# Moving the per-edge input loads of the GNN supertile loop from the sync queue to the scalar queue, with the last loop group unrolled

A Trainium2 kernel in raw Bass, reviewed for correctness before it was run.

## The reference

~~~python
import numpy as np
import jax
import jax.numpy as jnp
def _softmax(x, axis=-1):
    return jax.nn.softmax(x, axis=axis)
def _gelu(x):
    return jax.nn.gelu(x, approximate=True)
def _silu(x):
    return jax.nn.silu(x)
def _sigmoid(x):
    return jax.nn.sigmoid(x)
def _layernorm(x, axis=-1, eps=1e-05):
    m = jnp.mean(x, axis=axis, keepdims=True)
    v = jnp.var(x, axis=axis, keepdims=True)
    return (x - m) / jnp.sqrt(v + eps)
def _scatter_add(tgt, idx, src, axis=0):
    return tgt.at[idx].add(src)
def _segment_sum(src, seg, n):
    return jax.ops.segment_sum(src, seg, n)
kernel_name = 'mk_gnn_preln_d1_gnn_r8_f63f50'
def setup_inputs(seed: int=0):
    np.random.seed(seed)
    _w = jnp.asarray
    def _rec_inputs():
        import jax
        import jax.numpy as jnp
        _gk = jax.random.key(seed)
        x = -0.0005121 + 1.001 * jax.random.normal(jax.random.fold_in(_gk, 1), (12500, 64), jnp.float32)
        src = jax.random.randint(jax.random.fold_in(_gk, 2), (400000,), 0, 12500, jnp.int32)
        dst = jax.random.randint(jax.random.fold_in(_gk, 3), (400000,), 0, 12500, jnp.int32)
        _o = jnp.argsort(dst, stable=True)
        src = src[_o]
        dst = dst[_o]
        edge_attr_3 = 0.000669165 + 0.999965 * jax.random.normal(jax.random.fold_in(_gk, 11), (400000, 3), jnp.float32)
        return (x, src, dst, edge_attr_3)
    x, src, dst, edge_attr_3 = _rec_inputs()
    def _L0_gnn_setup():
        import jax, jax.numpy as jnp
        import numpy as np
        N, E = (6250, 100000)
        C, ED, L = (64, 3, 3)
        EPS = 1e-05
        def _layer_norm(h, g, b):
            mu = jnp.mean(h, axis=-1, keepdims=True)
            var = jnp.var(h, axis=-1, keepdims=True)
            return (h - mu) * jax.lax.rsqrt(var + EPS) * g + b
        key = jax.random.key(seed)
        ks = jax.random.split(key, 20)
        s = 0.1
        inp = {'x': jax.random.normal(ks[0], (N, C), dtype=jnp.float32), 'edge_index': jax.random.randint(ks[1], (2, E), 0, N, dtype=jnp.int64), 'edge_attr': jax.random.normal(ks[2], (E, ED), dtype=jnp.float32), 'W_node': jax.random.normal(ks[3], (L, C, C), dtype=jnp.float32) * s, 'W_e1': jax.random.normal(ks[4], (L, ED, C), dtype=jnp.float32) * s, 'b_e1': jnp.zeros((L, C), dtype=jnp.float32), 'W_e2': jax.random.normal(ks[5], (L, C, C), dtype=jnp.float32) * s, 'b_e2': jnp.zeros((L, C), dtype=jnp.float32), 'Wa1': jax.random.normal(ks[6], (L, 2 * C + ED, C), dtype=jnp.float32) * s, 'ba1': jnp.zeros((L, C), dtype=jnp.float32), 'Wa2': jax.random.normal(ks[7], (L, C, 1), dtype=jnp.float32) * s, 'ba2': jnp.zeros((L, 1), dtype=jnp.float32), 'bias': jnp.zeros((L, C), dtype=jnp.float32), 'ln_g': jnp.ones((L, C), dtype=jnp.float32), 'ln_b': jnp.zeros((L, C), dtype=jnp.float32)}
        return inp
    _L0_gnn_all = _L0_gnn_setup()
    _L0_gnn_in = {k: v for k, v in _L0_gnn_all.items() if k in ('W_node', 'W_e1', 'b_e1', 'W_e2', 'b_e2', 'Wa1', 'ba1', 'Wa2', 'ba2', 'bias', 'ln_g', 'ln_b')}
    del _L0_gnn_all
    return {'x': x, 'src': src, 'dst': dst, 'edge_attr_3': edge_attr_3, 'L0_gnn_W_node': _L0_gnn_in['W_node'], 'L0_gnn_W_e1': _L0_gnn_in['W_e1'], 'L0_gnn_b_e1': _L0_gnn_in['b_e1'], 'L0_gnn_W_e2': _L0_gnn_in['W_e2'], 'L0_gnn_b_e2': _L0_gnn_in['b_e2'], 'L0_gnn_Wa1': _L0_gnn_in['Wa1'], 'L0_gnn_ba1': _L0_gnn_in['ba1'], 'L0_gnn_Wa2': _L0_gnn_in['Wa2'], 'L0_gnn_ba2': _L0_gnn_in['ba2'], 'L0_gnn_bias': _L0_gnn_in['bias'], 'L0_gnn_ln_g': _L0_gnn_in['ln_g'], 'L0_gnn_ln_b': _L0_gnn_in['ln_b']}
def reference(x, src, dst, edge_attr_3, L0_gnn_W_node, L0_gnn_W_e1, L0_gnn_b_e1, L0_gnn_W_e2, L0_gnn_b_e2, L0_gnn_Wa1, L0_gnn_ba1, L0_gnn_Wa2, L0_gnn_ba2, L0_gnn_bias, L0_gnn_ln_g, L0_gnn_ln_b):
    import jax
    import jax.numpy as jnp
    def _L0_gnn_ref(x, edge_index, edge_attr, W_node, W_e1, b_e1, W_e2, b_e2, Wa1, ba1, Wa2, ba2, bias, ln_g, ln_b):
        import jax, jax.numpy as jnp
        import numpy as np
        N, E = (6250, 100000)
        C, ED, L = (64, 3, 3)
        EPS = 1e-05
        def _layer_norm(h, g, b):
            mu = jnp.mean(h, axis=-1, keepdims=True)
            var = jnp.var(h, axis=-1, keepdims=True)
            return (h - mu) * jax.lax.rsqrt(var + EPS) * g + b
        src = edge_index[0]
        dst = edge_index[1]
        n = x.shape[0]
        h = x
        for l in range(W_node.shape[0]):
            h_in = h
            hx = h @ W_node[l]
            ef = jax.nn.relu(edge_attr @ W_e1[l] + b_e1[l]) @ W_e2[l] + b_e2[l]
            xi = hx[dst]
            xj = hx[src]
            att_in = jnp.concatenate([xi, xj, edge_attr], axis=-1)
            a = jax.nn.sigmoid(jax.nn.relu(att_in @ Wa1[l] + ba1[l]) @ Wa2[l] + ba2[l])
            msg = a * (xj + ef)
            out = jax.ops.segment_sum(msg, dst, num_segments=n) + bias[l]
            out = _layer_norm(out, ln_g[l], ln_b[l])
            if l < W_node.shape[0] - 1:
                out = jax.nn.relu(out)
            h = out + h_in
        return h
    edge_index = jnp.stack([src, dst])
    h = jnp.maximum(_layernorm(x, axis=-1), 0.0)
    x = x + _L0_gnn_ref(h, edge_index, edge_attr_3, L0_gnn_W_node, L0_gnn_W_e1, L0_gnn_b_e1, L0_gnn_W_e2, L0_gnn_b_e2, L0_gnn_Wa1, L0_gnn_ba1, L0_gnn_Wa2, L0_gnn_ba2, L0_gnn_bias, L0_gnn_ln_g, L0_gnn_ln_b)
    return x
_drawn_inputs = setup_inputs
def setup_inputs(seed=0):
    import zlib
    import numpy as np
    out = dict(_drawn_inputs(seed))
    spreads = {'L0_gnn_b_e1': (0.0, 0.1),
     'L0_gnn_b_e2': (0.0, 0.1),
     'L0_gnn_ba1': (0.0, 0.8),
     'L0_gnn_ba2': (0.0, 0.8),
     'L0_gnn_bias': (0.0, 0.8),
     'L0_gnn_ln_g': (1.0, 0.2),
     'L0_gnn_ln_b': (0.0, 0.1)}
    factors = {'edge_attr_3': 3.251, 'L0_gnn_Wa1': 4.053, 'L0_gnn_Wa2': 4.747}
    for name, (base, spread) in spreads.items():
        noise = np.random.default_rng([zlib.crc32(name.encode()), seed]).standard_normal(out[name].shape)
        drawn = base * np.exp(spread * noise) if base else spread * noise
        out[name] = jnp.asarray(drawn.astype(out[name].dtype))
    for name, factor in factors.items():
        out[name] = (out[name] * factor).astype(out[name].dtype)
    return out
~~~

## The kernel before

This version passed the check below.

Parts that the change does not touch are left out, as marked.

~~~python
from contextlib import ExitStack
import numpy as np
import concourse.bass as bass
from concourse import mybir
F32 = mybir.dt.float32
BF16 = mybir.dt.bfloat16
I32 = mybir.dt.int32
I16 = mybir.dt.int16
ALU = mybir.AluOpType
ACT = mybir.ActivationFunctionType
AX = mybir.AxisListType
P = 128
TILES = 5
EDGES = P * TILES
WIN = 32
WIN_BITS = 5
PARTS = 3
PICK = PARTS * WIN
TERMS = 6
SLOTS = 4
AHEAD = SLOTS - 1
PAIR = 2
GB = 7
LB = 2
STRIDE = 12
SLACK = 8
LATE = 16384
EPS = 1e-5
START = SLOTS
NUMBERS = 6
PREP = 12
BEYOND_STEPS = 9
def gnn_kernel(nc, x, src_t, dst_t, dst, eattr_t, w_node, w_node_t, w_e1, b_e1, w_e2, b_e2,
               wa1, ba1, wa2, ba2, bias, ln_g, ln_b, ident, ones, window_row, part_mask, ones_bf, first_node, out):
    N, C = x.shape
    L = w_node.shape[0]
    E = dst.shape[0]
    S = E // EDGES
    ROUNDS = S // SLOTS
    T = E // P
    BLOCKS = -(-N // P)
    GROUPS = BLOCKS // GB
    LGROUPS = BLOCKS // LB
    ROWS = LB * P
    LATEST = latest(S, N)
    LOOPED = len(looped(S, N))
    NPAD = BLOCKS * P
    FULL = N // P
    REST = N - FULL * P
# ... lines 50 to 52 left out
    SP_ROWS = S // 5
    COPIES = S + AHEAD
    AFTER = list(range(LOOPED, LGROUPS))
    TURNS = [LGROUPS - len(AFTER) // 2, len(AFTER) // 2]
    A = eattr_t.shape[0]
    MSG = TILES * 3 * C
    ACC = max(NPAD, 8200 + T)
    HALF = ACC // 2
    ATTR = TERMS * A
    K = PICK + ATTR + PARTS
    BOTTOM = slice(PICK, P)
    SPLIT = 625 if (A * E // P) % 625 == 0 else A * E // P // 15
    SPLITS = A * E // P // SPLIT
    BLANK = BLOCKS // (SPLITS - 1)
    assert SPLITS * SPLIT * P == A * E and SPLITS % 2 == 1 and BLANK * (SPLITS - 1) == BLOCKS and 6 * SPLIT <= SLOTS * MSG and K <= P and PICK % 32 == 0
    ctx = ExitStack()
    with ctx:
        sb = lambda name, shape, dt=F32: ctx.enter_context(nc.sbuf_tensor(name, shape, dt))
        ps = lambda name, shape: ctx.enter_context(nc.psum_tensor(name, shape, F32))
        sem = lambda name: ctx.enter_context(nc.semaphore(name))
        dram = lambda name, shape, dt=F32: nc.dram_tensor(name, shape, dt, kind="Internal").ap()
# ... lines 74 to 185 left out
        s_acc = sem("acc_added")
        s_bd = sem("beyond_loads_landed")
        s_bg = sem("beyond_gathered")
        s_br = sem("beyond_rows_landed")
# ... lines 190 to 211 left out
"layer_constants_ready")
        block = ctx.enter_context(nc.Block())
        W_DMAS = 16 * (9 + 3 * L)
        LOADS = 16 * (2 + PARTS)
        PAIR_LOADS = 16 * (1 + PAIR + PARTS)
        IN_DMAS = 4 + SLOTS + 2 + 2 * TERMS + PARTS
        ASTEPS, BSTEPS, TSTEPS = 4, 5, 5
        LSTEPS = 5
        def done(l, s):
            return l * S + s + (START + 1)
        def freed(l, s, ring):
            return l * S + s + (START + 1 - ring)
        def uses(l, i, k):
            return l * (ROUNDS + (k == 0)) + i
        def pair_landed(l, i, k):
            p = k // PAIR
            whole = ROUNDS * PAIR_LOADS + (LOADS if p == 0 else 0)
            alone = isinstance(i, int) and i == ROUNDS
            return l * whole + i * PAIR_LOADS + (LOADS if alone else PAIR_LOADS)
        def mark(eng):
            eng.sem_inc(s_mark, 1)
        def supertiles(eng, stages, nodes=(), between=None):
            last = S - 1 + max((lag for lag, _ in stages), default=0)
            def rounds(i, first):
                for k in range(SLOTS):
                    for lag, body in stages:
                        body(i + (k - lag) // SLOTS, i * SLOTS + (k - lag), (k - lag) % SLOTS)
                    if first is not None:
                        g, r = first
                        for at, body in nodes:
                            if at == r * SLOTS + k:
                                body(g - LATEST, 0, g - LATEST, g * STRIDE - 1)
            for n in [*range(SLOTS)]:
                for lag, body in stages:
                    if n >= lag:
                        body(0, n - lag, n - lag)
            per = STRIDE // SLOTS
            plain = min(LATEST * per, ROUNDS) if nodes else ROUNDS
            with eng.Fori(1, plain) as i:
                rounds(i, None)
            if nodes and LOOPED:
                with eng.Fori(LATEST, LATEST + LOOPED) as g:
                    for r in range(per):
                        rounds(g * per + r, (g, r))
            for n in range(ROUNDS * SLOTS, last + 1):
                for lag, body in stages:
                    if n - lag < S:
                        body((n - lag) // SLOTS, n - lag, (n - lag) % SLOTS)
            if between is not None:
                between()
            turns = sorted((STRIDE * (e // 2 * 2) + at + e % 2, e, order) for e in range(len(AFTER))
                           for order, (at, _) in enumerate(nodes))
            for _, e, order in turns:
                nodes[order][1](AFTER[e], e % 2, e // 2 + (LOOPED if e % 2 == 0 else 0), S - 1)
        def first_groups(eng, *stages):
            last = GROUPS - 1 + max(lag for lag, _ in stages)
            peel = -(-max(lag for lag, _ in stages) // 2) * 2
            for n in range(peel):
                for lag, body in stages:
                    if n >= lag:
                        body(n - lag, (n - lag) // 2, (n - lag) % 2)
            with eng.Fori(peel // 2, GROUPS // 2) as q2:
                for u in range(2):
                    for lag, body in stages:
# ... lines 276 to 294 left out
        def h_group(q):
            return h[:, bass.ds(q * LB, LB), :]
        def beyond_total(eng):
            return eng.value_load(total_i[0:1, 0:1], min_val=0, max_val=S * BLOCKS * (P // WIN))
        def beyond(eng, l, body, total=None, after=None):
            mark(eng)
            if total is None:
                total = beyond_total(eng)
            with eng.If(total > 0):
                with eng.Fori(0, S) as s:
                    more = eng.value_load(more_i[0:1, bass.ds(s, 1)], min_val=0, max_val=BLOCKS * (P // WIN))
                    with eng.If(more > 0):
                        first = eng.value_load(first_i[0:1, bass.ds(s, 1)], min_val=0,
                                               max_val=S * BLOCKS * (P // WIN))
                        with eng.Fori(0, more) as v:
                            body(s, v, l * total + first + v)
                        eng.nop()
                    eng.nop()
                if after is not None:
                    after()
                eng.nop()
            eng.nop()
        def tab_view():
            return zr_ps[:, :, :].rearrange("p b (u f) -> p (b u) f", u=2)
        def zr_tile(par, j): return zr_ps[:, 2 * par + j // 4, (j % 4) * 2 * C:(j % 4 + 1) * 2 * C]
        def zr_all(par): return zr_ps[:, 2 * par:2 * par + 2, :].rearrange("p b (j f) -> p (b j) f", j=4)
        def z_part(par): return zr_all(par)[:, 0:TILES, 0:C]
        def r_part(par): return zr_all(par)[:, 0:TILES, C:2 * C]
        def dst_flat(): return acc[0:SP_ROWS, 0:5 * EDGES].bitcast(I32)
        def st_rel(): return acc[0:SP_ROWS, 3200:3200 + 5 * EDGES // 2].bitcast(I16)
        def number(r): return acc[0:SP_ROWS, 4800:4800 + NUMBERS * 5].rearrange("p (r n) -> p r n", n=5)[:, r, :]
        def numbers(): return acc[0:SP_ROWS, 4800:4800 + NUMBERS * 5].rearrange("p (r n) -> p r n", n=5)
        def st_base(): return acc[0:SP_ROWS, 4840:4845]
        def st_top(): return acc[0:SP_ROWS, 4845:4850]
        def st_first(): return acc[0:SP_ROWS, 4850:4855]
        def st_next(): return acc[0:SP_ROWS, 4855:4860]
        def off_all(): return acc[:, 5000:5000 + S]
        def number_row(r): return acc[0:1, 5640 + (r - 2) * S:5640 + (r - 1) * S]
        def dst_cols(): return acc[:, 8200:8200 + T].bitcast(I32)
        wa2_c, bias_c, g_c, b_c = (cur[:, n * C:(n + 1) * C] for n in range(4))
        ba2_c, floor_c, row_c = (cur[:, 4 * C + n:4 * C + n + 1] for n in range(3))
        @block.sync
        def _(sp):
            flat_in = eattr_t.rearrange("a e -> (a e)").rearrange("(p n) -> p n", p=P)
            flat_out = attr_d.rearrange("t (p n) -> p t n", p=P)
            sp.dma_start(dst_flat(), dst.rearrange("(p n) -> p n", p=SP_ROWS)).then_inc(s_dst, 16)
            sp.dma_start(st_first(), first_node.rearrange("(p n) -> p n", p=SP_ROWS)).then_inc(s_dst, 16)
# ... lines 342 to 347 left out
            for k in range(SLOTS):
                sp.dma_start(left[k][PICK + ATTR:K, :], ones_bf[0:PARTS, :]).then_inc(s_in, 16)
            sp.dma_start(pidx[:, :], window_row).then_inc(s_in, 16)
            def split_io(c, u, more, piece):
                sp.wait_ge(s_as_, 4 * c + 5)
                mark(sp)
                sp.dma_start(flat_out[:, :, bass.ds(c * SPLIT, SPLIT)], apart[:, u, :, :]).then_inc(s_ao[u], 16)
                if more:
                    sp.dma_start(ain[:, u, :], flat_in[:, bass.ds(c * SPLIT + 2 * SPLIT, SPLIT)]).then_inc(s_ai[u], 16)
                if piece:
                    sp.dma_start(table[bass.ds(NPAD + c * BLANK * P, BLANK * P)].rearrange("(b p) f -> p b f", p=P),
                                 zeros[:, 0:2 * C].unsqueeze(1).to_broadcast([P, BLANK, 2 * C])).then_inc(s_blank, 16)
            split_io(0, 0, True, True)
            sp.dma_start(src_all[:, 0:T], src_t).then_inc(s_src, 16)
# ... lines 362 to 364 left out
            sp.dma_start(acc[0:1, 5640:5640 + (NUMBERS - 2) * S], number_d[2:NUMBERS].rearrange("r n -> (r n)").unsqueeze(0)).then_inc(s_base_r, 16)
            split_io(1, 1, True, True)
            with sp.Fori(1, SPLITS // 2 - 1) as c2:
                for u in range(2):
                    split_io(c2 * 2 + u, u, True, True)
            split_io(SPLITS - 3, 0, True, True)
            split_io(SPLITS - 2, 1, False, True)
            split_io(SPLITS - 1, 0, False, False)
            for u in range(2):
                sp.wait_ge(s_ao[u], 16 * ((SPLITS + 1 - u) // 2) + 16)
            for u in range(2):
                sp.wait_ge(s_tw[u], GROUPS * 16 + 32)
            sp.wait_ge(s_prep, PREP)
            with sp.Fori(0, L) as l:
                for u in range(2):
                    sp.wait_ge(s_lp[u], l * TURNS[u] * 16 + 16)
                sp.wait_ge(s_acc, done(l, -1))
                mark(sp)
                attr_rows = attr_d.rearrange("t (a e) -> (t a) e", a=A)
                rel_row = rel_d.rearrange("(o s) n -> o (s n)", o=1)
                def loads(s, k, p_rows, landed):
                    width = len(p_rows) * EDGES
                    ring = slice(k * EDGES, k * EDGES + width)
                    sp.dma_start(rel_ring[:, ring], rel_row[:, bass.ds(s * EDGES, width)].to_broadcast([PICK, width])).then_inc(landed, 16)
                    for n, p_row in enumerate(p_rows):
                        sp.dma_start(right[0:PICK, k + n, 0:C], ptable[bass.ds(p_row, WIN)].rearrange("n t c -> (n t) c")).then_inc(landed, 16)
                    at = PICK
                    for parts in range(PARTS, 0, -1):
                        sp.dma_start(left_ring[at:at + parts * A, ring],
                                     attr_rows[0:parts * A, bass.ds(s * EDGES, width)]).then_inc(landed, 16)
                        at += parts * A
                def window(s, v, c):
                    node = sp.value_load(start_i[0:1, bass.ds(s, 1)], min_val=0, max_val=N + WIN)
                    sp.wait_ge(s_bs, c * BEYOND_STEPS + 1)
                    row_ = nc.s_assert_within(node + v * WIN + l * NPAD, 0, L * NPAD - WIN)
                    loads(s, 0, [row_], s_bd)
                beyond(sp, l, window)
                sp.wait_ge(s_bi, l + 1)
                mark(sp)
                round_rows = []
                def step(i, s, k):
                    alone = isinstance(i, int) and i == ROUNDS
                    if k % PAIR:
                        return
                    if k == 0:
                        _, bases = nc.values_load_multi_w_load_instructions(
                            base_i[0:1, bass.ds(s, 1 if alone else SLOTS)], engines=[mybir.EngineType.SP],
                            min_val=0, max_val=N - 1)
                        round_rows[:] = [nc.s_assert_within(base + l * NPAD, 0, L * NPAD - WIN) for base in bases]
                    width = 1 if alone else PAIR
                    sp.wait_ge(s_zr, freed(l, s + width - 1, SLOTS))
                    loads(s, k, round_rows[k:k + width], s_ld[k // PAIR])
                supertiles(sp, [(0, step)])
            for u in range(2):
                sp.wait_ge(s_out[u], 16 + 16 * TURNS[u] + (16 if (len(AFTER) - 1) % 2 == u else 0))
        @block.gpsimd
        def _(pool):
            pool.memset(wraw[:, :, :], 0.0)
            pool.memset(wn[:, :, :], 0.0)
            pool.memset(h[:, FULL, :], 0.0).then_inc(s_const, 1)
            pool.memset(src_all[:, T:], 0)
            pool.memset(zeros[:, :], 0.0)
            pool.memset(xg[:, :, :, :], 0.0)
            pool.memset(right[:, :, :], 0.0)
            pool.memset(eps_c[:, :], EPS)
            for l in range(L):
                pool.memset(every[:, l, 4 * C + 1:4 * C + 2], 0.0 if l < L - 1 else -3.0e38)
                pool.memset(every[:, l, 4 * C + 2:4 * C + 3], float(l % 2 * NPAD))
            for l in range(L + 1):
                pool.memset(table_row[:, l:l + 1], float(l % 2 * NPAD))
            pool.iota(iota_w[:, :], pattern=[[1, WIN]], base=0, channel_multiplier=0,
                      allow_small_or_imprecise_dtypes=True).then_inc(s_const, 1)
            for u in range(2):
                pool.sem_inc(s_ao[u], 16)
                pool.sem_inc(s_tw[u], 32)
            pool.sem_inc(s_as_, 1)
            def split(out_parts, whole, low, chain, n):
# ... lines 442 to 444 left out
                pool.wait_ge(chain, n + 2)
                mark(pool)
                pool.tensor_copy(out_parts(1), low).then_inc(chain, 1)
                pool.wait_ge(chain, n + 3)
                pool.tensor_tensor(out_parts(2), low, out_parts(1), ALU.subtract).then_inc(chain, 1)
            def split_chunk(c, i, u):
                pool.wait_ge(s_ai[u], 16 * i + 16)
                pool.wait_ge(s_ao[u], 16 * i + 16)
                pool.wait_ge(s_as_, 4 * c + 1)
                mark(pool)
                split(lambda t: apart[:, u, t, :], ain[:, u, :], alow[:, :], s_as_, 4 * c + 1)
            with pool.Fori(0, SPLITS // 2) as c2:
                for u in range(2):
                    split_chunk(c2 * 2 + u, c2, u)
            split_chunk(SPLITS - 1, SPLITS // 2, 0)
            pool.wait_ge(s_prep, PREP)
            mark(pool)
            pool.memset(acc[:, 0:HALF], 0.0).then_inc(s_zero, 1)
            pool.wait_ge(s_blank, 16 * (SPLITS - 1))
            for u in range(2):
                pool.wait_ge(s_ao[u], 16 * ((SPLITS + 1 - u) // 2) + 16)
            for u in range(2):
                pool.wait_ge(s_tw[u], GROUPS * 16 + 32)
            total = beyond_total(pool)
            with pool.Fori(0, L) as l:
                for u in range(2):
                    pool.wait_ge(s_lw[u], l * TURNS[u] * 16 + 16)
                mark(pool)
                def gather(k, landed, at=None):
                    at = k if at is None else at
                    for j in range(TILES):
                        pool.indirect_dma_start(
                            out=msg[k][:, j, 0:2 * C], out_offset=None, in_=table,
                            in_offset=bass.IndirectOffsetOnAxis(ap=idx[:, at, j:j + 1], axis=0)).then_inc(landed, 16)
                def window(s, v, c):
                    pool.wait_ge(s_bs, c * BEYOND_STEPS + 2)
                    mark(pool)
                    gather(0, s_bg, SLOTS)
                    pool.wait_ge(s_bg, 16 * TILES)
# ... lines 484 to 489 left out
                def step(i, s, k):
# ... lines 491 to 493 left out
                    gather(k, s_gat[k])
                supertiles(pool, [(0, step)])
        @block.scalar
        def _(act):
# ... lines 498 to 502 left out
            for t in range(TERMS):
                rows = slice(PICK + t * A, PICK + (t + 1) * A)
                act.dma_start(wraw[rows, :, 0:C], wa1[:, 2 * C:2 * C + A, :].rearrange("l a c -> a l c")).then_inc(s_in, 16)
                act.dma_start(wraw[rows, :, C:2 * C], w_e1.rearrange("l a c -> a l c")).then_inc(s_in, 16)
            for t in range(PARTS):
                row_ = PICK + ATTR + t
                act.dma_start(wraw[row_:row_ + 1, :, C:2 * C], b_e1.rearrange("(o l) c -> o l c", o=1)).then_inc(s_in, 16)
            for dst_ap, src_ap in [
                    (wnt[:, :, :], w_node_t.rearrange("l a b -> a l b")),
                    (wab[:, :, C:2 * C], wa1[:, 0:C].rearrange("l a b -> a l b")),
                    (wab[:, :, 0:C], wa1[:, C:2 * C].rearrange("l a b -> a l b")),
                    (wo[C:2 * C, :, :], w_e2.rearrange("l a b -> a l b")),
                    (every[:, :, 0:C], wa2.rearrange("l c a -> a l c").to_broadcast([P, L, C])),
                    (every[:, :, C:2 * C], bias.unsqueeze(0).to_broadcast([P, L, C])),
                    (every[:, :, 2 * C:3 * C], ln_g.unsqueeze(0).to_broadcast([P, L, C])),
                    (every[:, :, 3 * C:4 * C], ln_b.unsqueeze(0).to_broadcast([P, L, C])),
                    (ba2_all[:, :], ba2.rearrange("l a -> a l").to_broadcast([P, L]))]:
                act.dma_start(dst_ap, src_ap).then_inc(s_w, 16)
            for l in range(L):
                at = (l - 1) % L
                act.dma_start(wn[0:C, at, C:2 * C], w_node[l]).then_inc(s_w, 16)
                act.dma_start(wn[C:C + 1, at, 0:C], ba1[l:l + 1]).then_inc(s_w, 16)
                act.dma_start(wn[C:C + 1, at, C:2 * C], b_e2[l:l + 1]).then_inc(s_w, 16)
            act.wait_ge(s_fl, 10)
            act.dma_start(number_d.rearrange("r (p n) -> p r n", p=SP_ROWS), numbers()).then_inc(s_base_w, 16)
            act.dma_start(rel_d.rearrange("(p a) n -> p (a n)", p=SP_ROWS), st_rel()).then_inc(s_base_w, 16)
            act.sem_inc(s_tabs, 1)
            act.sem_inc(s_r, START)
# ... lines 531 to 540 left out
            def first_stage(q, i, u):
                act.wait_ge(s_ln0, (q + 1) * LSTEPS + 1)
                act.copy(hs[:, u, :, :], h[:, bass.ds(q * GB, GB), :]).then_inc(s_hs, 1)
            def first_rows(q, i, u):
                act.wait_ge(s_tab, q + 1)
                act.wait_ge(s_tw[u], i * 32 + 32)
                act.copy(tabs[:, u, :, :], tab_view()[:, 0:GB, 0:3 * C]).then_inc(s_tabs, 1)
            def first_store(q, i, u):
                rows = lambda t: t[bass.ds(q * (GB * P), GB * P)].rearrange("(b p) f -> p b f", p=P)
                act.wait_ge(s_pp, q * 4 + 5)
                act.dma_start(rows(table), tabs[:, u, :, 0:2 * C]).then_inc(s_tw[u], 16)
                act.dma_start(rows(ptable.rearrange("n t c -> n (t c)")),
                              pparts[:, u, :, :, :].rearrange("p b t c -> p b (t c)")).then_inc(s_tw[u], 16)
            first_groups(act, (1, first_hT), (0, first_root), (0, first_stage), (3, first_store), (2, first_rows))
            act.wait_ge(s_prep, PREP)
            act.wait_ge(s_const, 2)
            act.copy(acc[:, HALF:], zeros[:, 0:1].to_broadcast([P, ACC - HALF])).then_inc(s_zero, 1)
            act.wait_ge(s_src, 16)
            def index_rows(k, s, row):
                return act.activation(idx[:, k, :], src_all[:, bass.ds(s * TILES, TILES)], ACT.Identity, bias=row)
            def first_indices(l):
                for k in range(AHEAD):
                    index_rows(k, k, table_row[:, bass.ds(l, 1)]).then_inc(s_idx, 1)
            first_indices(0)
            with act.Fori(0, L) as l:
                act.wait_ge(s_acc, done(l, -1))
                act.wait_ge(s_cur, l + 1)
                def window(s, v, c):
                    act.wait_ge(s_bs, c * BEYOND_STEPS + 1)
                    index_rows(SLOTS, s, row_c).then_inc(s_bs, 1)
                    act.wait_ge(s_bs, c * BEYOND_STEPS + 4)
                    act.activation(msg[0][:, :, 2 * C:3 * C], r_part(0), ACT.Relu).then_inc(s_bs, 1)
                    act.wait_ge(s_bs, c * BEYOND_STEPS + 6)
                    act.activation(a[:, 0, :], logit[:, 0, :], ACT.Sigmoid, bias=ba2_c).then_inc(s_bs, 1)
                beyond(act, l, window)
                act.wait_ge(s_bi, l + 1)
                def lay_out(i, s, k):
                    act.wait_ge(s_zsum, freed(l, s, SLOTS))
                    index_rows(k, s, row_c).then_inc(s_idx, 1)
                def next_indices():
                    act.wait_ge(s_zsum, done(l, S - 1))
                    mark(act)
                    first_indices(l + 1)
                def take_r(i, s, k):
                    act.wait_ge(s_zr, done(l, s))
                    act.wait_ge(s_sc, freed(l, s, SLOTS))
                    act.activation(msg[k][:, :, 2 * C:3 * C], r_part(k % 2), ACT.Relu).then_inc(s_r, 1)
                def attention(i, s, k):
                    act.wait_ge(s_log, done(l, s))
                    act.wait_ge(s_ahot, freed(l, s, 2))
                    act.activation(a[:, k % 2, :], logit[:, k % 2, :], ACT.Sigmoid, bias=ba2_c).then_inc(s_a, 1)
                def indices(i, s, k):
                    n = k + AHEAD
                    lay_out(i + n // SLOTS, s + AHEAD, n % SLOTS)
                def stage_acc(q, u, v, s):
                    act.wait_ge(s_acc, done(l, s))
                    act.wait_ge(s_up, group_freed(l, q, u))
                    act.copy(accs[:, u, :], acc_group(q)).then_inc(s_as, 1)
                def load_x(q, u, v, s):
                    with act.If(l > L - 2):
                        act.wait_ge(s_o, q + (1 - u))
                        if isinstance(q, int) and q == LGROUPS - 1:
                            act.dma_start(xg[:, u, 0, :], x[FULL * P - P:FULL * P, :]).then_inc(s_xg[u], 16)
                            act.dma_start(xg[0:REST, u, 1, :], x[FULL * P:N, :]).then_inc(s_xg[u], 16)
                        else:
                            act.dma_start(xg[:, u, :, :], x[bass.ds(q * ROWS, ROWS)].rearrange("(b p) c -> p b c", p=P)).then_inc(s_xg[u], 16)
                    act.nop()
# ... lines 608 to 610 left out
                def stage_h(q, u, v, s):
                    with act.If(l < L - 1):
                        act.wait_ge(s_ub, (l * LGROUPS + q + 1) * BSTEPS + 1)
                        act.wait_ge(s_ltr, group_freed(l, q, u))
                        act.copy(hs[:, u, 0:LB, :], h_group(q)).then_inc(s_lhs, 1)
                    act.nop()
                def take_hT(q, u, v, s):
                    with act.If(l < L - 1):
                        act.wait_ge(s_ltr, group_done(l, q))
                        act.wait_ge(s_ltp, group_freed(l, q, u))
                        act.copy(hT[0:C, u, 0:ROWS], transpose_bank(u)).then_inc(s_lht, 1)
                    act.nop()
                def store(q, u, v, s):
                    with act.If(l < L - 1):
                        rows = lambda t, row: t[bass.ds(row, ROWS)].rearrange("(b p) f -> p b f", p=P)
                        act.wait_ge(s_lt, (l * LGROUPS + q) * TSTEPS + 2)
                        act.dma_start(rows(table, ((l + 1) & 1) * NPAD + q * ROWS), tabs[:, u, 0:LB, 0:2 * C]).then_inc(s_lw[u], 16)
                        act.wait_ge(s_lt, (l * LGROUPS + q + 1) * TSTEPS + 1)
                        act.dma_start(rows(ptable.rearrange("n t c -> n (t c)"),
                                           nc.s_assert_within(l * NPAD + (q * ROWS + NPAD), 0, L * NPAD - ROWS)),
                                      pparts[:, u, 0:LB, :, :].rearrange("p b t c -> p b (t c)")).then_inc(s_lp[u], 16)
                    act.nop()
                    with act.If(l > L - 2):
                        act.wait_ge(s_o, q + 2)
                        if isinstance(q, int) and q == LGROUPS - 1:
                            act.dma_start(out[FULL * P - P:FULL * P, :], tabs[:, u, 0, 0:C]).then_inc(s_out[u], 16)
                            act.dma_start(out[FULL * P:N, :], tabs[0:REST, u, 1, 0:C]).then_inc(s_out[u], 16)
                        else:
                            act.dma_start(out[bass.ds(q * ROWS, ROWS)].rearrange("(b p) c -> p b c", p=P),
                                          tabs[:, u, 0:LB, 0:C]).then_inc(s_out[u], 16)
                    act.nop()
                supertiles(act, [(0, take_r), (1, attention), (0, indices)],
                           [(2, stage_acc), (3, load_x), (5, root), (7, stage_h), (9, take_hT), (11, store)],
                           next_indices)
        @block.tensor
        def _(pe):
            pe.sem_inc(s_zr, START)
            pe.sem_inc(s_sc, START)
            pe.wait_ge(s_in, IN_DMAS * 16)
            for s_ in (s_up, s_ltr, s_ltp):
                pe.sem_inc(s_, 1)
            pe.wait_ge(s_w, W_DMAS)
            for l in range(L):
                t = pe.matmul(composite(l),
                              wnt[:, l, :], wab[:, l, :], start=True, stop=True)
            t.then_inc(s_comp, 1)
            pe.wait_ge(s_wn, 1)
            mark(pe)
            def first_transposes(q, i, u):
                pe.wait_ge(s_hs, q + 1)
                mark(pe)
                for j in range(GB):
                    t = pe.transpose(first_transpose_bank(u)[0:C, j // 4, (j % 4) * P:(j % 4 + 1) * P], hs[:, u, j, :], idn[:, :])
# ... lines 664 to 673 left out
            pe.wait_ge(s_prep, PREP)
            with pe.Fori(0, L) as l:
                pe.wait_ge(s_acc, done(l, -1))
                pe.wait_ge(s_wer, l + 1)
                def zr_product(par, k):
                    for j in range(TILES):
                        t = pe.matmul(zr_tile(par, j), left[k][0:K, j * P:(j + 1) * P], right[0:K, k, :],
                                      start=True, stop=True)
                    return t
# ... lines 683 to 694 left out
                def products(i, s, k):
                    pe.wait_ge(s_ld[k // PAIR], pair_landed(l, i, k))
                    pe.wait_ge(s_pick, done(l, s))
                    pe.wait_ge(s_zsum, freed(l, s, 2))
# ... lines 699 to 727 left out
        def _(dve):
# ... lines 729 to 742 left out
            dve.tensor_tensor(st_rel().rearrange("p (a n) -> p a n", n=EDGES), f3,
                              number(0).unsqueeze(2).to_broadcast([SP_ROWS, 5, EDGES]), ALU.subtract).then_inc(s_fl, 1)
            dve.wait_ge(s_in, IN_DMAS * 16)
            low = lambda t: t[BOTTOM]
# ... lines 747 to 760 left out
            dve.wait_ge(s_we, 7)
            dve.tensor_copy(wo[0:C, :, :], idn[0:C, 0:C].unsqueeze(1).to_broadcast([C, L, C])).then_inc(s_prep, 1)
            dve.wait_ge(s_const, 2)
            def squares(raw, sq, mid, stats, width, chain, n):
                dve.tensor_reduce(stats[:, 0, :], raw, axis=AX.X, op=ALU.add).then_inc(chain, 1)
                dve.wait_ge(chain, n + 1)
# ... lines 767 to 814 left out
            dve.tensor_tensor(rel_all[:, :].rearrange("p (s j) -> p s j", j=TILES),
                              dst_cols().rearrange("p (s j) -> p s j", j=TILES),
                              off_all().unsqueeze(2).to_broadcast([P, S, TILES]), ALU.subtract).then_inc(s_prep, 1)
            dve.tensor_copy(base_i[0:1, :], number_row(2)).then_inc(s_prep, 1)
            dve.tensor_copy(add_base[0:1, AHEAD:], number_row(2))
# ... lines 820 to 838 left out
            with dve.Fori(0, L) as l:
# ... lines 840 to 842 left out
                dve.tensor_copy(cur[:, :], every[:, bass.ds(l, 1), :]).then_inc(s_cur, 1)
                dve.tensor_copy(right[BOTTOM, :, :], wrow[BOTTOM, bass.ds(l, 1), :].to_broadcast([P - PICK, SLOTS, 2 * C])).then_inc(s_wer, 1)
                dve.wait_ge(s_cur, l + 1)
                def window(s, v, c):
                    node = dve.value_load(start_i[0:1, bass.ds(s, 1)], min_val=0, max_val=N + WIN)
                    at = c * BEYOND_STEPS + 1
                    dve.wait_ge(s_bs, at + 1)
                    dve.wait_ge(s_bd, (c + 1) * LOADS)
                    dve.tensor_copy(woff[:, :], start_off[:, bass.ds(s, 1)])
                    dve.drain()
# ... lines 853 to 861 left out
                    dve.tensor_tensor(hot[:, 0, :, :], iota_w[:, :].unsqueeze(1).to_broadcast([P, TILES, WIN]),
                                      drel[:, :].unsqueeze(2).to_broadcast([P, TILES, WIN]), ALU.is_equal).then_inc(s_bs, 1)
                    dve.wait_ge(s_bs, at + 4)
                    dve.wait_ge(s_br, c + 1)
                    dve.tensor_tensor(z[:, :, :], z_part(0), msg[0][:, :, 0:C], ALU.add)
# ... lines 867 to 870 left out
                    dve.tensor_reduce(logit[:, 0, :], zw[:, :, :], axis=AX.X, op=ALU.add).then_inc(s_bs, 1)
                    dve.wait_ge(s_bs, at + 6)
                    dve.tensor_tensor(ahot[:, 0, :, :], hot[:, 0, :, :],
                                      a[:, 0, :].unsqueeze(2).to_broadcast([P, TILES, WIN]), ALU.mult).then_inc(s_bs, 1)
                    dve.wait_ge(s_bs, at + 8)
                    row = nc.s_assert_within(node + v * WIN, 0, N - 1)
                    win = acc[:, bass.ds(row, WIN)]
# ... lines 878 to 880 left out
                def window_pick(i, s, k):
                    dve.wait_ge(s_ld[k // PAIR], pair_landed(l, i, k))
                    dve.tensor_scalar(left[k][0:PICK, :], rel[k][:, :], pidx[0:PICK, :], None, ALU.is_equal).then_inc(s_pick, 1)
                def z_sum(i, s, k):
                    dve.wait_ge(s_r, done(l, s))
# ... lines 886 to 901 left out
                def hot_times_a(i, s, k):
                    dve.wait_ge(s_a, done(l, s))
                    dve.wait_ge(s_hot, done(l, s))
                    dve.tensor_tensor(ahot[:, k % 2, :, :], hot[:, k % 2, :, :],
                                      a[:, k % 2, :].unsqueeze(2).to_broadcast([P, TILES, WIN]), ALU.mult).then_inc(s_ahot, 1)
                round_bases = []
                def add(i, s, k):
# ... lines 909 to 944 left out
                def results(q, u, v, s):
# ... lines 946 to 956 left out
                    with dve.If(l > L - 2):
                        dve.wait_ge(s_ub, (l * LGROUPS + q + 1) * BSTEPS + 1)
                        dve.wait_ge(s_lw[u], (L - 1) * TURNS[u] * 16 + 16)
                        dve.wait_ge(s_out[u], v * 16 + 16)
                        dve.wait_ge(s_xg[u], v * 16 + (32 if isinstance(q, int) and q == LGROUPS - 1 else 16))
                        dve.tensor_tensor(tabs[:, u, 0:LB, 0:C], h_group(q), xg[:, u, :, :], ALU.add).then_inc(s_o, 1)
                    dve.nop()
                supertiles(dve, [(0, window_pick), (1, z_sum), (1, edge_hot), (1, z_weighted), (2, hot_times_a),
                                 (1, logits), (3, add)], [(4, centre), (6, new_h), (10, results)])
def latest(supertiles, nodes):
    behind = 1
    while any(supertiles * (q + 1) * LB * P / nodes + SLACK > STRIDE * (q + behind)
              for q in looped(supertiles, nodes, behind)):
        behind += 1
    return behind
def looped(supertiles, nodes, behind=None):
    behind = behind or latest(supertiles, nodes)
    strides = (supertiles - 1) // STRIDE
    return range(max(0, min(strides - behind, -(-nodes // (LB * P)) - 1)))
def first_node(supertiles, nodes):
    behind, count = latest(supertiles, nodes), len(looped(supertiles, nodes))
    taken = np.clip(np.arange(supertiles) // STRIDE - behind + 1, 0, count)
    return (taken * LB * P).astype(np.float32)
_WEIGHTS = ["W_node", "W_e1", "b_e1", "W_e2", "b_e2", "Wa1", "ba1", "Wa2", "ba2", "bias", "ln_g", "ln_b"]
# ... lines 981 to 1007 left out
def kernel(**inputs):
# ... lines 1009 to 1012 left out
    args = [nc.dram_tensor(k, a.shape, mybir.dt.from_np(a.dtype), kind="ExternalInput").ap() for k, a in arrays.items()]
    out = nc.dram_tensor("out_dram", arrays["x_dram"].shape, F32, kind="ExternalOutput").ap()
# ... lines 1015 to 1017 left out
~~~

## The change

The change divides each supertile pair's loads between two issuing engines. SP keeps the `ptable` window rows, while ACT issues the relative-index and attribute rows through a shared `edge_loads` helper. ACT starts each layer with two pairs and then issues the pair that begins three supertiles ahead, directly after `take_r` has seen the product that frees those slots. The last node group is unrolled in Python so that supertile numbers are plain integers where the final single supertile and the end of the stream need special handling.

~~~diff
--- before.py
+++ after.py
@@ -249,11 +249,13 @@
             plain = min(LATEST * per, ROUNDS) if nodes else ROUNDS
             with eng.Fori(1, plain) as i:
                 rounds(i, None)
             if nodes and LOOPED:
-                with eng.Fori(LATEST, LATEST + LOOPED) as g:
+                with eng.Fori(LATEST, LATEST + LOOPED - 1) as g:
                     for r in range(per):
                         rounds(g * per + r, (g, r))
+                for r in range(per):
+                    rounds((LATEST + LOOPED - 1) * per + r, (LATEST + LOOPED - 1, r))
             for n in range(ROUNDS * SLOTS, last + 1):
                 for lag, body in stages:
                     if n - lag < S:
                         body((n - lag) // SLOTS, n - lag, (n - lag) % SLOTS)
@@ -313,8 +315,19 @@
                 if after is not None:
                     after()
                 eng.nop()
             eng.nop()
+        rel_row = rel_d.rearrange("(o s) n -> o (s n)", o=1)
+        attr_rows = attr_d.rearrange("t (a e) -> (t a) e", a=A)
+        def edge_loads(eng, s, k, many, landed):
+            width = many * EDGES
+            ring = slice(k * EDGES, k * EDGES + width)
+            eng.dma_start(rel_ring[:, ring], rel_row[:, bass.ds(s * EDGES, width)].to_broadcast([PICK, width])).then_inc(landed, 16)
+            at = PICK
+            for parts in range(PARTS, 0, -1):
+                eng.dma_start(left_ring[at:at + parts * A, ring],
+                              attr_rows[0:parts * A, bass.ds(s * EDGES, width)]).then_inc(landed, 16)
+                at += parts * A
         def tab_view():
             return zr_ps[:, :, :].rearrange("p b (u f) -> p (b u) f", u=2)
         def zr_tile(par, j): return zr_ps[:, 2 * par + j // 4, (j % 4) * 2 * C:(j % 4 + 1) * 2 * C]
         def zr_all(par): return zr_ps[:, 2 * par:2 * par + 2, :].rearrange("p b (j f) -> p (b j) f", j=4)
@@ -379,26 +392,16 @@
                 for u in range(2):
                     sp.wait_ge(s_lp[u], l * TURNS[u] * 16 + 16)
                 sp.wait_ge(s_acc, done(l, -1))
                 mark(sp)
-                attr_rows = attr_d.rearrange("t (a e) -> (t a) e", a=A)
-                rel_row = rel_d.rearrange("(o s) n -> o (s n)", o=1)
-                def loads(s, k, p_rows, landed):
-                    width = len(p_rows) * EDGES
-                    ring = slice(k * EDGES, k * EDGES + width)
-                    sp.dma_start(rel_ring[:, ring], rel_row[:, bass.ds(s * EDGES, width)].to_broadcast([PICK, width])).then_inc(landed, 16)
-                    for n, p_row in enumerate(p_rows):
-                        sp.dma_start(right[0:PICK, k + n, 0:C], ptable[bass.ds(p_row, WIN)].rearrange("n t c -> (n t) c")).then_inc(landed, 16)
-                    at = PICK
-                    for parts in range(PARTS, 0, -1):
-                        sp.dma_start(left_ring[at:at + parts * A, ring],
-                                     attr_rows[0:parts * A, bass.ds(s * EDGES, width)]).then_inc(landed, 16)
-                        at += parts * A
+                def load_right(k, p_row, landed):
+                    sp.dma_start(right[0:PICK, k, 0:C], ptable[bass.ds(p_row, WIN)].rearrange("n t c -> (n t) c")).then_inc(landed, 16)
                 def window(s, v, c):
                     node = sp.value_load(start_i[0:1, bass.ds(s, 1)], min_val=0, max_val=N + WIN)
                     sp.wait_ge(s_bs, c * BEYOND_STEPS + 1)
                     row_ = nc.s_assert_within(node + v * WIN + l * NPAD, 0, L * NPAD - WIN)
-                    loads(s, 0, [row_], s_bd)
+                    edge_loads(sp, s, 0, 1, s_bd)
+                    load_right(0, row_, s_bd)
                 beyond(sp, l, window)
                 sp.wait_ge(s_bi, l + 1)
                 mark(sp)
                 round_rows = []
@@ -412,9 +415,10 @@
                             min_val=0, max_val=N - 1)
                         round_rows[:] = [nc.s_assert_within(base + l * NPAD, 0, L * NPAD - WIN) for base in bases]
                     width = 1 if alone else PAIR
                     sp.wait_ge(s_zr, freed(l, s + width - 1, SLOTS))
-                    loads(s, k, round_rows[k:k + width], s_ld[k // PAIR])
+                    for n in range(width):
+                        load_right(k + n, round_rows[k + n], s_ld[k // PAIR])
                 supertiles(sp, [(0, step)])
             for u in range(2):
                 sp.wait_ge(s_out[u], 16 + 16 * TURNS[u] + (16 if (len(AFTER) - 1) % 2 == u else 0))
         @block.gpsimd
@@ -555,8 +559,11 @@
             act.wait_ge(s_prep, PREP)
             act.wait_ge(s_const, 2)
             act.copy(acc[:, HALF:], zeros[:, 0:1].to_broadcast([P, ACC - HALF])).then_inc(s_zero, 1)
             act.wait_ge(s_src, 16)
+            for u in range(2):
+                act.wait_ge(s_ao[u], 16 * ((SPLITS + 1 - u) // 2) + 16)
+            mark(act)
             def index_rows(k, s, row):
                 return act.activation(idx[:, k, :], src_all[:, bass.ds(s * TILES, TILES)], ACT.Identity, bias=row)
             def first_indices(l):
                 for k in range(AHEAD):
@@ -580,8 +587,17 @@
                 def next_indices():
                     act.wait_ge(s_zsum, done(l, S - 1))
                     mark(act)
                     first_indices(l + 1)
+                def pair_loads(s, k, many):
+                    edge_loads(act, s, k, many, s_ld[k // PAIR])
+                for k in range(0, SLOTS, PAIR):
+                    pair_loads(k, k, PAIR)
+                def next_pair(i, s, k):
+                    ahead = SLOTS - 1
+                    if k % PAIR == PAIR - 1 and not (isinstance(s, int) and s + ahead >= S):
+                        many = 1 if isinstance(s, int) and s + ahead == S - 1 else PAIR
+                        pair_loads(s + ahead, (k + ahead) % SLOTS, many)
                 def take_r(i, s, k):
                     act.wait_ge(s_zr, done(l, s))
                     act.wait_ge(s_sc, freed(l, s, SLOTS))
                     act.activation(msg[k][:, :, 2 * C:3 * C], r_part(k % 2), ACT.Relu).then_inc(s_r, 1)
@@ -638,9 +654,9 @@
                         else:
                             act.dma_start(out[bass.ds(q * ROWS, ROWS)].rearrange("(b p) c -> p b c", p=P),
                                           tabs[:, u, 0:LB, 0:C]).then_inc(s_out[u], 16)
                     act.nop()
-                supertiles(act, [(0, take_r), (1, attention), (0, indices)],
+                supertiles(act, [(0, take_r), (0, next_pair), (1, attention), (0, indices)],
                            [(2, stage_acc), (3, load_x), (5, root), (7, stage_h), (9, take_hT), (11, store)],
                            next_indices)
         @block.tensor
         def _(pe):
~~~

## The check

The check is the build for the chip, then a run in the instruction-level simulator with its race detector on. The run must end, and the outputs must be finite and agree with the reference within bounds. The ways it can end:

A. it passes
B. a data race: two accesses to the same memory (SBUF, PSUM or DRAM) that nothing orders, a PSUM bank conflict among them
C. a semaphore race: a wait that different increments can meet, or an increment or clear that is not ordered with a wait and can change what the wait sees
D. deadlock or hang: instructions wait on each other for ever, whether the build finds the cycle, the simulator stops, or the run times out
E. NaN or inf turns up in an output or on the way
F. wrong values: finite, but they differ from the reference by more than the check allows
G. a read of memory that was never written or still holds another tile's data, or an access out of bounds
H. the build refuses the kernel: no space, an operand or instruction that the hardware rules do not allow, or a check of the builder such as low-precision accumulation
I. the chip stops the program with an error

## The review, before the run

Numbers used: S = 625, ROUNDS = 156, SLOTS = 4, LGROUPS = 49. `latest` gives LATEST = 5, so LOOPED = 47, `per` = 3 and `plain` = 15.

**Ring reuse (rel_ring, attribute rows of left_ring).** The writer is now the ACT DMA. The readers are `window_pick` on DVE and `zr_product` on PE.
- `next_pair` has no wait of its own. It relies on `act.wait_ge(s_zr, done(l, s))` in `take_r`, the stage just before it.
- At k=1 it loads s+3 and s+4 into slots 0 and 1, which held s-1 and s. At k=3 it fills slots 2 and 3 in the same way.
- Product s being done implies product s-1 is done. Both implied `s_pick`, so DVE has finished with `rel`.
- SP's old condition, `freed(l, s + width - 1, SLOTS)`, names the same product.
- This is the place that deserves the least trust: the ordering needs the wait to hold ACT's stream, not only the activation after it. The Trainium skill's VectorE page lists a wait among the instructions the sequencer handles alone, and its DMA page puts waits on the issuing sequencer.

**Layer start.** The two opening `pair_loads` have no `s_zr` wait.
- ACT has already passed `s_acc >= done(l, -1)`, so every add of the previous layer, and hence every product, is finished.
- It has also passed `s_bi >= l + 1`, which SP already relied on to reuse slot 0 after the `beyond` windows.

**s_ld counts.** A full pair gets 4 ACT DMAs (64) and 2 SP DMAs (32), total 96 = `PAIR_LOADS`. The lone supertile 624 gets 64 + 16 = 80 = `LOADS`.
- Two queues now feed one semaphore, so early increments could in principle satisfy a wait.
- ACT's round i+1 increments on `s_ld[0]` follow product 4i+1, which needed the full 96(i+1). SP's pair loads follow the same product, and DVE's wait precedes `s_pick`. The same holds for `s_ld[1]`.
- No increment from a later round can exist when a wait is pending.

**Coverage and end.** Loads start at 0 and 2, then s=1→4, 3→6, …, 619→622, 621→624.
- At s=621, `s + ahead == S - 1` gives `many = 1`. At s=623 the sum is 626 and the load is skipped. At s=624, k=0 and nothing is issued.
- These cases need integer s. The symbolic loop is now g=5..50, rounds 15..152, with largest s=611 loading 614 and 615, in bounds. Rounds 153..155 are unrolled and s is an int there.

**Unrolled group.** It passes q=46, u=0, v=46, s=611, the values the loop would have produced. Node bodies already run with int q for 47 and 48, and the special case is `q == LGROUPS - 1`, which 46 does not meet. Stage bodies already run with int i and s in the tail; i=153..155 does not trigger `i == ROUNDS`. The omitted part of `add` gets the same int pattern as the tail, k=1,2,3,0.

**DRAM reads on ACT.**
- `attr_d`: the new waits are 16·8+16 = 144 and 16·7+16 = 128, matching 8 and 7 chunk stores plus the initial 16, as on SP and Pool.
- `rel_d`: ACT's own DMA writes it, with no direct `s_base_w` wait before ACT reads it. The order appears to run through SP's number load and DVE to `s_prep`. Pool already depends on it when it clears `acc`, where `st_rel` lies.
- `ptable` is still read only by SP, behind `s_tw` and `s_lp`.

**Deadlock.** At supertile m, ACT has issued loads at least up to m+3. Node waits such as `stage_acc` at 12g+2 need add(12g-1), for which DVE must pick 12g+2; that pair was issued after `take_r(12g-1)`. `stage_h` and `take_hT` need only stages before ACT's own position.

**Shapes and numerics.** The attribute rows are still 9+6+3 = 18, and widths and slices are unchanged. Arithmetic is untouched. The unrolling adds a few register loads on DVE, which looks modest.

Chances: A 0.88, B 0.04, C 0.02, D 0.02, E 0.002, F 0.01, G 0.008, H 0.015, I 0.005.

Forecast: A

## The result

The version passed the check. It also gave the right result on a Trainium2 chip.

## Which parts matter

Each of these was run through the same check:

- the change without its part at lines 559 to 559 (from `def index_rows(k, s, row):`) of the kernel before: failed with a data race ("RaceCondition: Single-core race (core 0) / READ(attr_parts) without proper synchronization with prior op WRITE(attr_parts) that updates attribute_parts_written1 to 128, but this READ only waited on attribute_parts_written1 >= 112. Both are SDMA packets (numbered per (queue, engine) ring, over the whole run, in the order their producers registered them): prior is packets on HWDGE queue of SP (qSPDynamicHW) engines 0,1,2,3,4,5,6,7,8,9,10,11,12,13,14,15 (#55 on engine 0); current is packets on HWDGE queue of Activation (qActDynamicHW) engines 0,1,2,3,4,5,6,")

## Why

**Attribute rows in DRAM.** This is the only place where a run decides. The `attr_d` stores are SP DMAs counted on `s_ao[u]`, and the reads now also come from ACT's queue. With A·E/P = 9375 and SPLIT = 625 there are 15 chunks: 8 on u=0 and 7 on u=1, plus the 16 that Pool adds at the start. The final values are therefore 144 and 128, which is what the new lines ask for:
`act.wait_ge(s_ao[u], 16 * ((SPLITS + 1 - u) // 2) + 16)`

Without that part the check reported a race on `attr_parts`. The prior write brings `attribute_parts_written1` to 128, but the read had only waited for 112. The number 112 equals `pool.wait_ge(s_ao[u], 16 * i + 16)` at i = 6, the last odd chunk that Pool splits. It looks as if ACT inherited Pool's partial wait through another semaphore; the full path is not printed. SP's own wait on `s_ao` does not serve ACT, although both issue the same kind of load.

**Ring slots.** `edge_loads` overwrites `rel_ring` and rows of `left_ring`. `next_pair` follows `take_r`, which waits `s_zr >= done(l, s)`. At k=1 it fills slots 0 and 1, last used by s-1 and s; at k=3 it fills slots 2 and 3 in the same way. SP's wait for a pair starting at n = s+3 is `freed(l, n + 1, SLOTS)` = l·S+s+5, which is exactly `done(l, s)`. `products` waits `s_pick`, so DVE has also finished with `rel`. Listing `next_pair` before `take_r` would leave the second slot of the pair unprotected (not run).

**Start of a layer.** The two opening `pair_loads` have no slot wait of their own. They come after `act.wait_ge(s_acc, done(l, -1))` and `act.wait_ge(s_bi, l + 1)`, both of which SP also passed before its first step. SP's steps also waited on `s_zr`; the `s_acc` wait covers that here, since an add follows its product.

**Counts on `s_ld`.** A pair takes 4 ACT DMAs and 2 SP DMAs, 6·16 = 96 = `PAIR_LOADS`. Supertile 624 takes 4 + 1, so 80 = `LOADS`. Increments of the next round on the same semaphore can start only after a product that needed the present round's full sum, so they cannot fill a pending wait.

**End of the stream.** LATEST = 5 and LOOPED = 47, so the node loop now covers rounds 15 to 152 and rounds 153 to 155 are Python. There s is an integer. At s=621, `s + ahead == S - 1` sets `many` to 1; at s=623 the load is skipped. With the last group still symbolic, s=621 would have loaded 624 and 625 and s=623 would have loaded 626 and 627, all but 624 past the last supertile. The lone supertile's own count is 80 either way, since `edge_loads` issues four DMAs whatever `many` is.

**Unrolled group.** It calls the node bodies with q=46, u=0, v=46, s=611, the values the loop would have used. The special case for q = 48 is not met.

**Not settled.** ACT's read of `rel_d`, which ACT's own DMA writes, passed the detector, but some lines of its path (through `s_base_w`, SP's number load and `s_prep`) are left out. No run isolates the `s_zr` ordering, the `s_ld` counts or the unrolling. No timing is shown.

## On a chip

A simulator pass leaves open whether real DMA completions on two queues that feed one semaphore behave as modelled; the Trainium skill's DMA page warns that DMAs in flight on a shared semaphore can fill each other's count. Here each `s_ld` wait asks for the full sum through its own round, and the reported run on a Trainium2 chip gave the right result. Nothing shown says how many chip runs there were.

## The review in hindsight

The forecast was right. For the one part tested by removal, the deciding step was under "DRAM reads on ACT": it counted the `s_ao` waits as 144 and 128, "matching 8 and 7 chunk stores plus the initial 16, as on SP and Pool". The run without that part shows it is needed, since ACT is otherwise ordered only to 112 on the odd half; the even half's wait was not removed alone.

The review gave the least trust to the `s_zr` wait instead. Its doubt was whether that wait holds ACT's whole stream, and it answered from two skill pages. The equality it stated between `take_r`'s wait and SP's old `freed` value holds when worked out: both are l·S+s+5. It did not ask what ACT would have known about `attr_d` without the new lines, so it recorded the added waits as matching rather than as essential.

The weakest argument is the `rel_d` order, which "appears to run through SP's number load and DVE to `s_prep`". It was marked as uncertain, and the lines that would close it are not all printed. The coverage count (621→624 with `many = 1`, 623 skipped) and the 96 and 80 sums are correct.

## What to carry to other kernels

When a DMA moves to another issuing engine, list every wait the old engine had passed before it, including those far earlier in the setup, and repeat on the new engine each one that guards the moved load's memory and that it does not already inherit. A wait on one engine's stream does not by itself order another's: here ACT was covered to 112 of the 128 it needed, and the detector called it a race. When two queues feed one semaphore, check that each wait asks for the full sum of its round's DMAs and that no later round's increments can arrive before that sum is reached.
